# A change to a kernel

A Trainium2 kernel in Tile. Each change is traced through the code before it is run; then its result is given, and at the end why.

## The inputs

From the reference program:

~~~python
kernel_name = 'mk_seq_postln_d2_jaxref_r8_89d953'
~~~

The reference program's inputs, by name, type and shape:

~~~text
L0_attn_x: float32 [32, 256, 128]
L0_attn_w_qkv: float32 [384, 128]
L0_attn_w_out: float32 [128, 128]
L0_attn_b_out: float32 [128]
L0_ffn_W_fc: float32 [512, 128]
L0_ffn_ln_w: float32 [512]
L0_ffn_ln_b: float32 [512]
L0_ffn_W_proj: float32 [128, 512]
L1_attn_ln_g: float32 [128]
L1_attn_ln_b: float32 [128]
L1_attn_W_kv: float32 [128, 256]
L1_attn_W_x: float32 [16, 16]
L1_attn_W_xa: float32 [16, 16]
L1_attn_W_out: float32 [128, 128]
L1_ffn_w_gate: int32 [384, 128]
L1_ffn_w_up: int32 [384, 128]
L1_ffn_w_down: int32 [128, 384]
~~~

## The kernel

This version passes the check below. Lines that stand in the diff are not repeated here, as marked.

~~~python
# ... lines 1 to 3 stand in the diff
import concourse.tile as tile
from concourse import mybir
from concourse.masks import make_identity
from concourse._compat import with_exitstack
F32 = mybir.dt.float32
F32R = mybir.dt.float32r
I32 = mybir.dt.int32
AF = mybir.ActivationFunctionType
ALU = mybir.AluOpType
AX = mybir.AxisListType
PSUM = bass.MemoryType.PSUM
P = 128
D = 128
H = 16
S = 256
NB = 32
# ... lines 20 to 26 stand in the diff
HID1 = 384
NC0 = HID0 // P
NC1 = HID1 // P
# ... lines 30 to 35 stand in the diff
    tc: tile.TileContext,
    x,
    w_qkvT,
    w_outT,
    b_out,
    cos_t,
    sin_t,
    w_fcT,
    ln_w0,
    ln_b0,
    w_projT,
    ln_g1,
    ln_b1,
    w_kv,
    w_xT,
    w_out1,
    w_gateT,
    w_upT,
    w_downT,
    out,
):
    nc = tc.nc
    xv = x.rearrange("(g b p t) d -> g p b t d", g=NG, b=GB, p=P)
# ... lines 59 to 68 stand in the diff
    sm = ctx.enter_context(tc.tile_pool(name="sm", bufs=4))
    X = {}
    def load_x(g):
        X[g] = xpool.tile([P, GT, D], F32, tag="X", name=f"X{g}", bufs=7)
        nc.sync.dma_start(X[g].rearrange("p (b t) d -> p b t d", b=GB), xv[g])
    def cload(name, ap, shape, dt=F32, tag=None):
        t = const.tile(shape, dt, name=name) if tag is None else wk.tile(shape, dt, tag=tag, name=name, bufs=1 if tag in ("t1", "t2", "gt") else 2)
        nc.sync.dma_start(t, ap)
        return t
    load_x(0)
    ident = const.tile([P, P], F32, name="ident")
    make_identity(nc, ident)
    wqkv = cload("wqkv", w_qkvT, [P, 3 * D])
    cosT = cload("cosT", cos_t, [P, 2 * D])
    sinT = cload("sinT", sin_t, [P, 2 * D])
    wout0 = cload("wout0", w_outT, [P, D])
    bout = cload("bout", b_out.rearrange("(o d) -> o d", o=1).broadcast_to([P, D]), [P, D])
    wfc_raw = cload("wfc_raw", w_fcT, [P, HID0], tag="t1")
    wpj_raw = cload("wpj_raw", w_projT.rearrange("(c p) d -> p c d", p=P), [P, NC0, D], tag="t2")
    lnw = cload("lnw", ln_w0.rearrange("(c p) -> p c", p=P), [P, NC0])
    lnb = cload("lnb", ln_b0.rearrange("(c p) -> p c", p=P), [P, NC0])
    lng1 = cload("lng1", ln_g1.rearrange("(p o) -> p o", o=1), [P, 1])
    lnb1 = cload("lnb1", ln_b1.rearrange("(p o) -> p o", o=1), [P, 1])
    wkv = cload("wkv", w_kv, [P, 2 * D])
    wx = cload("wx", w_xT.rearrange("(o h) g -> o (h g)", o=1).broadcast_to([P, H * H]), [P, H * H])
    wout1 = cload("wout1", w_out1, [P, D])
    wg_i = cload("wg_i", w_gateT, [P, HID1], I32, tag="xhi")
    wu_i = cload("wu_i", w_upT, [P, HID1], I32, tag="xlo")
    wd_i = cload("wd_i", w_downT.rearrange("(c p) d -> p c d", p=P), [P, NC1, D], I32, tag="gt")
    ones = const.tile([P, P], F32, name="ones")
    nc.vector.memset(ones, 1.0)
    nhalf = const.tile([P, 1], F32, name="nhalf")
    nc.vector.memset(nhalf, -0.5)
    zero8 = const.tile([8, P], F32, name="zero8")
# ... lines 103 to 109 stand in the diff
                t[3:P:16, 1].bitcast(F32).rearrange("p c (x t) -> p (c x) t", t=P),
                ones[0:8].unsqueeze(1).broadcast_to([8, 4 * GT, P]),
            )
            QKB[l, i] = t
    V0 = [const.tile([P, GW, H, 32], F32, name=f"V0_{i}") for i in range(2)]
    for t in V0:
        nc.gpsimd.memset(t, 0.0)
        for c in range(4):
            nc.gpsimd.memset(t[:, :, 4 * c : 4 * c + 4, 9 * (c % 2) + 8 : 9 * (c % 2) + 9], 1.0)
    V1 = [const.tile([P, GW, 4, VW], F32, name=f"V1_{i}") for i in range(2)]
    for t in V1:
        nc.gpsimd.memset(t[:, :, :, D : D + 1], 1.0)
    def ternary(raw, n, name):
# ... lines 123 to 134 stand in the diff
        nc.vector.tensor_scalar(pos, raw, th, None, ALU.is_gt)
        nc.vector.scalar_tensor_tensor(q, raw, nth, pos, ALU.is_lt, ALU.subtract)
        nc.vector.tensor_scalar(q, q.bitcast(F32), -1.0, None, ALU.mult)
# ... lines 138 to 144 stand in the diff
        )
    cb = const.tile([P, 1], F32, name="cb")
    nc.vector.tensor_copy(cb, cb_ps[:, 0:1])
    wg = const.tile([P, HID1], F32R, name="wg")
    nc.vector.tensor_copy(wg, wg_i)
    wu = const.tile([P, HID1], F32R, name="wu")
# ... lines 151 to 156 stand in the diff
        nc.gpsimd.tensor_scalar(rstd, mv[:, :, 1], LN_EPS, None, ALU.add)
        nc.gpsimd.tensor_tensor(rstd, rstd, nhalf.broadcast_to([P, n]), ALU.pow)
        nc.gpsimd.tensor_tensor(nb, mv[:, :, 0], rstd, ALU.mult)
        nc.gpsimd.tensor_scalar(nb, nb, -1.0, None, ALU.mult)
        return rstd, nb
    def stats(y, n, nm):
        st = sm.tile([P, n, 6], F32, tag="st", name=f"st{nm}")
        mv = sm.tile([P, n, 2], F32, tag="mv", name=f"mv{nm}")
        for t in range(n):
            nc.vector.bn_stats(st[:, t, :], y[:, t, :])
            nc.vector.bn_aggr(mv[:, t, :], st[:, t, :])
        return rstd_of(mv, n, nm)
# ... lines 169 to 299 stand in the diff
                        q[rr, 1, c, :],
                        start=True,
# ... lines 302 to 329 stand in the diff
                q[rr, 0, c, :],
                start=True,
# ... lines 332 to 343 stand in the diff
                nc.gpsimd.tensor_copy(
                    v0v[:, t, :, 4 * ci : 4 * ci + 4, 9 * ci : 9 * ci + 8], vc[:, t, :, 4 * ci : 4 * ci + 4, :]
                )
# ... lines 347 to 356 stand in the diff
                            v0[:, jt, 8 * cp + 4 * ci + r, :],
                            es[2 * cp + ci, r][:, jt, :],
                            start=(ci == 0 and jt == 0),
                            stop=(ci == 1 and jt == 1),
                            tile_position=(0, 32 * r),
                        )
            nc.scalar.copy(oT[:, cp, :], po)
# ... lines 364 to 594 stand in the diff
]
def _layout(inputs):
    import numpy as np
    perm = np.concatenate([8 * h + np.array([0, 2, 4, 6, 1, 3, 5, 7]) for h in range(H)])
    w = np.asarray(inputs["L0_attn_w_qkv"])
    rows = np.concatenate([perm, D + perm, 2 * D + np.arange(D)])
    inv = np.float32(1.0) / np.float32(10000.0) ** (np.arange(0, 8, 2, dtype=np.float32) / np.float32(8))
    ang = np.outer(np.arange(S, dtype=np.float32), inv.astype(np.float32)).astype(np.float32)
    cs, sn = np.cos(ang).astype(np.float32), np.sin(ang).astype(np.float32)
    cos8 = np.tile(np.concatenate([cs, cs], axis=1), (1, H))
    sin8 = np.tile(np.concatenate([-sn, sn], axis=1), (1, H))
    a = {
        "x": np.asarray(inputs["L0_attn_x"]).reshape(NB * S, D),
        "w_qkvT": w[rows].T,
        "w_outT": np.asarray(inputs["L0_attn_w_out"]).T,
        "b_out": inputs["L0_attn_b_out"],
        "cos_t": cos8.reshape(P, 2 * D),
        "sin_t": sin8.reshape(P, 2 * D),
        "w_fcT": np.asarray(inputs["L0_ffn_W_fc"]).T,
        "ln_w0": inputs["L0_ffn_ln_w"],
        "ln_b0": inputs["L0_ffn_ln_b"],
        "w_projT": np.asarray(inputs["L0_ffn_W_proj"]).T,
        "ln_g1": inputs["L1_attn_ln_g"],
        "ln_b1": inputs["L1_attn_ln_b"],
        "w_kv": inputs["L1_attn_W_kv"],
        "w_xT": np.asarray(inputs["L1_attn_W_x"]).T,
        "w_out1": inputs["L1_attn_W_out"],
        "w_gateT": np.asarray(inputs["L1_ffn_w_gate"]).T,
        "w_upT": np.asarray(inputs["L1_ffn_w_up"]).T,
        "w_downT": np.asarray(inputs["L1_ffn_w_down"]).T,
    }
    return {k: np.ascontiguousarray(v) for k, v in a.items()}
def kernel(**inputs):
    import numpy as np
    import concourse.bacc as bacc
    from concourse.bass_utils import run_bass_kernel_spmd
    laid = _layout(inputs)
    nc = bacc.Bacc("TRN2", target_bir_lowering=False, num_devices=1)
    arrays, args = {}, []
    for name in _NAMES:
        a = laid[name]
        arrays[f"in_{name}"] = a
        args.append(nc.dram_tensor(f"in_{name}", a.shape, mybir.dt.from_np(a.dtype), kind="ExternalInput").ap())
    args.append(nc.dram_tensor("out_0", (NB * S, D), F32, kind="ExternalOutput").ap())
    with tile.TileContext(nc) as tc:
        fused_kernel(tc, *args)
    r = run_bass_kernel_spmd(nc, [arrays], core_ids=[0])
    return np.asarray(r.results[0]["out_0"]).reshape(NB, S, D)
~~~

## The check

Each version is built for the chip and then run in the instruction-level simulator with its race detector on. The run must end, and the outputs must be finite and agree with the reference within bounds. A version can fail by a data race, a semaphore race, a deadlock, NaN or inf, wrong values, a read of memory that it has not written, or a refusal by the build. The simulator fills memory that was never written with NaN and refuses most reads of bytes that still belong to an earlier tile. Tile gives a tile its slot at its first write; tiles of one tag take their slots in the order in which the code first writes them, while other ready work may be reordered; a deadlock over slots is found when the kernel is built.

## Change 1, to the kernel above

~~~diff
--- before.py
+++ after.py
@@ -1,3 +1,4 @@
+import heapq
 import math
 from contextlib import ExitStack
 import concourse.bass as bass
@@ -20,7 +21,6 @@
 GB = 2
 NG = NB // GB
 GW = 2
-NQK = 2
 GT = GW * GB
 TOK = GT * P
 HID0 = 512
@@ -30,6 +30,9 @@
 SCALE = 1.0 / 127.0
 LN_EPS = 1e-5
 VW = 129
+ACT_HEADS = (3, 7, 11, 15)
+T_PREP0, T_MAX0, T_ATT0, T_POST0, T_FFN0 = 0.0, 22.0, 41.25, 60.0, 86.0
+T_PREP1, T_MAX1, T_ATT1, T_POST1, T_FFN1 = 116.0, 131.5, 148.75, 169.5, 200.0
 @with_exitstack
 def fused_kernel(
     ctx: ExitStack,
@@ -59,10 +62,7 @@
     ov = out.rearrange("(g b p t) d -> g p b t d", g=NG, b=GB, p=P)
     const = ctx.enter_context(tc.tile_pool(name="const", bufs=1))
     xpool = ctx.enter_context(tc.tile_pool(name="xpool", bufs=1))
-    psA = ctx.enter_context(tc.tile_pool(name="psA", bufs=2, space=PSUM))
-    psB = ctx.enter_context(tc.tile_pool(name="psB", bufs=2, space=PSUM))
-    psC = ctx.enter_context(tc.tile_pool(name="psC", bufs=2, space=PSUM))
-    psM = ctx.enter_context(tc.tile_pool(name="psM", bufs=2, space=PSUM))
+    ps = ctx.enter_context(tc.tile_pool(name="ps", bufs=8, space=PSUM))
     wk = ctx.enter_context(tc.tile_pool(name="wk", bufs=2))
     ep = ctx.enter_context(tc.tile_pool(name="ep", bufs=6))
     qkp = ctx.enter_context(tc.tile_pool(name="qkp", bufs=3))
@@ -103,7 +103,7 @@
     nc.vector.memset(zero8, 0.0)
     QKB = {}
     for l in range(2):
-        for i in range(NQK):
+        for i in range(2):
             t = const.tile([P, 2, 4, TOK], F32R, name=f"QK{l}_{i}")
             nc.gpsimd.memset(t.bitcast(F32), 0.0)
             nc.sync.dma_start(
@@ -123,12 +123,12 @@
         q = const.tile([P, n], F32R, name=name)
         rs = sm.tile([P, 1], F32, name=name + "_rs")
         nc.vector.tensor_reduce(rs, raw, AX.X, ALU.add, apply_absolute_value=True)
-        ps = psM.tile([P, 512], F32, tag="m", name=name + "_ps")
-        nc.tensor.matmul(ps[:, 0:1], ones, rs, start=True, stop=True)
+        pt = ps.tile([P, 512], F32, tag="p", name=name + "_ps")
+        nc.tensor.matmul(pt[:, 0:1], ones, rs, start=True, stop=True)
         th = sm.tile([P, 1], F32, name=name + "_th")
         nth = sm.tile([P, 1], F32, name=name + "_nth")
         cnt = float(P * n)
-        nc.vector.tensor_scalar(th, ps[:, 0:1], 1.0 / cnt, 1e-6, ALU.mult, ALU.add)
+        nc.vector.tensor_scalar(th, pt[:, 0:1], 1.0 / cnt, 1e-6, ALU.mult, ALU.add)
         nc.vector.tensor_scalar(nth, th, -0.5, None, ALU.mult)
         nc.vector.tensor_scalar(th, th, 0.5, None, ALU.mult)
         pos = wk.tile([P, n], F32, tag="hn", name=name + "_pos", bufs=1)
@@ -138,7 +138,7 @@
         return q
     wfc = ternary(wfc_raw, HID0, "wfc")
     wpj = ternary(wpj_raw.rearrange("p c d -> p (c d)"), HID0, "wpj").rearrange("p (c d) -> p c d", c=NC0)
-    cb_ps = psM.tile([P, 512], F32, tag="m", name="cb_ps")
+    cb_ps = ps.tile([P, 512], F32, tag="p", name="cb_ps")
     for c in range(NC0):
         nc.tensor.matmul(
             cb_ps[:, 0:1], wpj[:, c, :].bitcast(F32), lnb[:, c : c + 1], start=(c == 0), stop=(c == NC0 - 1)
@@ -151,6 +151,8 @@
     nc.vector.tensor_copy(wu, wu_i)
     wd = const.tile([P, NC1, D], F32, name="wd")
     nc.vector.tensor_copy(wd, wd_i)
+    def bank(nm):
+        return ps.tile([P, TOK], F32, tag="p", name=nm)
     def rstd_of(mv, n, nm):
         rstd = sm.tile([P, n], F32, tag="rstd", name=f"rstd{nm}")
         nb = sm.tile([P, n], F32, tag="nb", name=f"nb{nm}")
@@ -169,131 +171,116 @@
     def normalise(dst, y, rstd, nb, n):
         for t in range(n):
             nc.scalar.activation(dst[:, t, :], y[:, t, :], AF.Identity, bias=nb[:, t : t + 1], scale=rstd[:, t : t + 1])
-    def psm(nm, n=TOK):
-        return psM.tile([P, n], F32, tag="m", name=nm)
     def transposes(src, n, nm):
-        ps = psm(f"tp{nm}", n * P)
+        pt = bank(f"tp{nm}")
         for t in range(n):
-            nc.tensor.transpose(ps[:, t * P : (t + 1) * P], src[:, t, :], ident)
-        return ps
-    QK = {}
-    VV = {}
-    ACC = {}
+            nc.tensor.transpose(pt[:, t * P : (t + 1) * P], src[:, t, :], ident)
+        return pt[:, 0 : n * P]
+    def split(pt, thi, tlo, nm, bufs):
+        hi = wk.tile([P, TOK], F32R, tag=thi, name=f"hi{nm}", bufs=bufs)
+        lo = wk.tile([P, TOK], F32R, tag=tlo, name=f"lo{nm}", bufs=bufs)
+        nc.scalar.copy(hi, pt)
+        nc.vector.tensor_tensor(lo, pt, hi.bitcast(F32), ALU.subtract)
+        return hi, lo
+    def xs(b):
+        o = GW * (b % GB)
+        return X[b // GB][:, o : o + GW, :]
+    QK, VV, ACC = {}, {}, {}
     def stack(l, g, hi, lo):
-        q = QKB[l, g % NQK]
+        q = QKB[l, g % 2]
         for b in range(GB):
             QK[l, GB * g + b] = q[:, :, :, b * S : (b + 1) * S]
         nc.sync.dma_start(
             q[3:P:16, 0].bitcast(F32).rearrange("p c (x t) -> p (c x) t", t=P),
             zero8.unsqueeze(1).broadcast_to([8, 4 * GT, P]),
         )
-        for c in range(4):
-            rows = slice(32 * c, 32 * c + 32)
-            for w in range(2):
-                for s_ in range(3):
-                    src = lo if s_ == 2 - w else hi
-                    nc.sync.dma_start(q[s_:P:4, w, c, :].bitcast(F32), src[w][rows].bitcast(F32))
-            yield
+        for w in range(2):
+            for c in range(4):
+                rows = slice(32 * c, 32 * c + 32)
+                for s in range(3):
+                    src = lo if s == 2 - w else hi
+                    nc.sync.dma_start(q[s:P:4, w, c, :].bitcast(F32), src[w][rows].bitcast(F32))
+                yield 0.7
+    def load(g):
+        load_x(g)
+        yield 0
     def prep0(g):
         nm = f"p{g}"
-        x4 = X[g]
-        pt = transposes(x4, GT, nm)
+        pt = transposes(X[g], GT, nm)
         xT = wk.tile([P, TOK], F32, tag="xT", name=f"xT{nm}")
         nc.scalar.copy(xT, pt)
-        yield
+        yield 2
         t1 = wk.tile([P, 2, TOK], F32, tag="t1", name=f"t1{nm}", bufs=1)
         t2 = wk.tile([P, 2, TOK], F32, tag="t2", name=f"t2{nm}", bufs=1)
-        for w in range(2):
-            ps = psm(f"pqk{nm}_{w}")
+        sn3 = sinT.rearrange("p (h e d) -> p h e d", e=2, d=4)
+        for w in range(3):
+            pj = bank(f"pj{nm}_{w}")
             for t in range(GT):
-                nc.tensor.matmul(
-                    ps[:, t * D : (t + 1) * D],
-                    xT[:, t * P : (t + 1) * P],
-                    wqkv[:, w * D : (w + 1) * D],
-                    start=True,
-                    stop=True,
-                )
-            ps2 = ps.rearrange("p (b k) -> p b k", b=GB)
+                ts_ = slice(t * P, (t + 1) * P)
+                nc.tensor.matmul(pj[:, ts_], xT[:, ts_], wqkv[:, w * D : (w + 1) * D], start=True, stop=True)
+            if w == 2:
+                v = wk.tile([P, GT, D], F32, tag="v0", name=f"v{nm}")
+                nc.scalar.copy(v.rearrange("p t d -> p (t d)"), pj)
+                VV[0, g] = v
+                yield 2
+                continue
+            pj2 = pj.rearrange("p (b k) -> p b k", b=GB)
             nc.vector.tensor_tensor(
-                t1[:, w].rearrange("p (b k) -> p b k", b=GB),
-                ps2,
-                cosT.unsqueeze(1).broadcast_to([P, GB, S]),
-                ALU.mult,
+                t1[:, w].rearrange("p (b k) -> p b k", b=GB), pj2, cosT.unsqueeze(1).broadcast_to([P, GB, S]), ALU.mult
             )
-            ps3 = ps2.rearrange("p b (h e d) -> p b h e d", e=2, d=4)
+            pj3 = pj2.rearrange("p b (h e d) -> p b h e d", e=2, d=4)
             t23 = t2[:, w].rearrange("p (b h e d) -> p b h e d", b=GB, e=2, d=4)
-            sn3 = sinT.rearrange("p (h e d) -> p h e d", e=2, d=4)
             for e in range(2):
                 nc.vector.tensor_tensor(
                     t23[:, :, :, e, :],
-                    ps3[:, :, :, 1 - e, :],
+                    pj3[:, :, :, 1 - e, :],
                     sn3[:, :, e, :].unsqueeze(1).broadcast_to([P, GB, 2 * H, 4]),
                     ALU.mult,
                 )
             nc.gpsimd.tensor_tensor(t1[:, w], t1[:, w], t2[:, w], ALU.add)
-            yield
-        pv = psm(f"pv{nm}")
-        for t in range(GT):
-            nc.tensor.matmul(
-                pv[:, t * D : (t + 1) * D],
-                xT[:, t * P : (t + 1) * P],
-                wqkv[:, 2 * D : 3 * D],
-                start=True,
-                stop=True,
-            )
-        v = wk.tile([P, GT, D], F32, tag="v0", name=f"v{nm}")
-        nc.scalar.copy(v.rearrange("p t d -> p (t d)"), pv)
-        VV[0, g] = v
-        yield
-        hi = wk.tile([P, 2, TOK], F32R, tag="qhi", name=f"qhi{nm}", bufs=1)
-        lo = wk.tile([P, 2, TOK], F32R, tag="qlo", name=f"qlo{nm}", bufs=1)
+            yield 2
+        his, los = [], []
         for w in range(2):
-            pt = psm(f"qT{nm}_{w}")
-            for t in range(GT):
-                nc.tensor.transpose(pt[:, t * P : (t + 1) * P], t1[:, w, t * P : (t + 1) * P], ident)
-            nc.scalar.copy(hi[:, w], pt)
-            nc.vector.tensor_tensor(lo[:, w], pt, hi[:, w].bitcast(F32), ALU.subtract)
-            yield
-        yield from stack(0, g, [hi[:, 0], hi[:, 1]], [lo[:, 0], lo[:, 1]])
+            pt = transposes(t1[:, w].rearrange("p (t d) -> p t d", d=P), GT, f"{nm}q{w}")
+            hi, lo = split(pt, f"qhi{w}", f"qlo{w}", f"{nm}q{w}", 1)
+            his.append(hi)
+            los.append(lo)
+            yield 1.5
+        yield from stack(0, g, his, los)
     def prep1(g):
         nm = f"r{g}"
         x4 = X[g]
         xn = wk.tile([P, GT, D], F32, tag="xn", name=f"xn{nm}", bufs=1)
         rstd, nb = stats(x4, GT, nm)
-        yield
+        yield 2
         normalise(xn, x4, rstd, nb, GT)
-        yield
+        yield 2
         pt = transposes(xn, GT, nm)
         hT = wk.tile([P, TOK], F32, tag="xT", name=f"hT{nm}")
         nc.scalar.activation(hT, pt, AF.Identity, bias=lnb1, scale=lng1)
-        yield
-        ps = psm(f"pq{nm}")
-        nc.tensor.matmul(ps, wkv[:, 0:D], hT, start=True, stop=True)
-        hi = wk.tile([P, TOK], F32R, tag="qhi1", name=f"qhi{nm}", bufs=1)
-        lo = wk.tile([P, TOK], F32R, tag="qlo1", name=f"qlo{nm}", bufs=1)
-        nc.scalar.copy(hi, ps)
-        nc.vector.tensor_tensor(lo, ps, hi.bitcast(F32), ALU.subtract)
-        yield
-        yield from stack(1, g, [hi, hi], [lo, lo])
-        pv = psm(f"pv{nm}")
+        yield 1.5
+        pq = bank(f"pq{nm}")
+        nc.tensor.matmul(pq, wkv[:, 0:D], hT, start=True, stop=True)
+        hi, lo = split(pq, "qhi2", "qlo2", f"{nm}q", 1)
+        yield 1
+        pv = bank(f"pv{nm}")
         for t in range(GT):
-            nc.tensor.matmul(
-                pv[:, t * D : (t + 1) * D], hT[:, t * P : (t + 1) * P], wkv[:, D : 2 * D], start=True, stop=True
-            )
+            ts_ = slice(t * P, (t + 1) * P)
+            nc.tensor.matmul(pv[:, ts_], hT[:, ts_], wkv[:, D : 2 * D], start=True, stop=True)
         v = wk.tile([P, GT, D], F32, tag="v1", name=f"v{nm}")
         nc.scalar.copy(v.rearrange("p t d -> p (t d)"), pv)
         VV[1, g] = v
-        yield
+        yield 1
+        yield from stack(1, g, [hi, hi], [lo, lo])
     def maxes(l, b):
         nm = f"{l}_{b}"
         q = QK[l, b]
-        M = sm.tile([P, GW, H], F32, tag="M", name=f"M{nm}")
+        M = sm.tile([P, GW, H], F32, tag=f"M{l}", name=f"M{nm}", bufs=2)
         for c in range(4):
             for r in range(4):
-                h = 4 * c + r
                 rr = slice(32 * r, 32 * r + 32)
-                pa = psA.tile([P, 2, S], F32, tag="a", name=f"pa{nm}_{h}")
-                for it in range(2):
+                pa = bank(f"pa{nm}_{c}{r}").rearrange("p (t k) -> p t k", t=GW)
+                for it in range(GW):
                     nc.tensor.matmul(
                         pa[:, it, :],
                         q[rr, 0, c, it * P : (it + 1) * P],
@@ -302,28 +289,27 @@
                         stop=True,
                         tile_position=(32 * r, 0),
                     )
-                nc.vector.tensor_reduce(M[:, :, h], pa, AX.X, ALU.max)
-                yield
-        MN = sm.tile([P, GW, H, 2], F32R, tag="MN", name=f"MN{nm}")
+                nc.vector.tensor_reduce(M[:, :, 4 * c + r], pa, AX.X, ALU.max)
+                yield 1
+        MN = sm.tile([P, GW, H, 2], F32R, tag=f"MN{l}", name=f"MN{nm}", bufs=2)
         nc.vector.tensor_scalar(MN[:, :, :, 0], M, -1.0, None, ALU.mult)
-        nc.vector.scalar_tensor_tensor(
-            MN[:, :, :, 1], M, -1.0, MN[:, :, :, 0].bitcast(F32), ALU.mult, ALU.subtract
-        )
-        pm = psm(f"pm{nm}", S)
+        nc.vector.scalar_tensor_tensor(MN[:, :, :, 1], M, -1.0, MN[:, :, :, 0].bitcast(F32), ALU.mult, ALU.subtract)
+        yield 0.7
+        pm = bank(f"pm{nm}")
         for t in range(GW):
             nc.tensor.transpose(
                 pm[0:32, t * P : (t + 1) * P], MN[:, t].rearrange("p h x -> p (h x)").bitcast(F32), ident
             )
         mT = sm.tile([32, S], F32R, tag="mT", name=f"mT{nm}", bufs=2)
-        nc.scalar.copy(mT, pm[0:32, :])
+        nc.scalar.copy(mT, pm[0:32, 0:S])
         for c in range(4):
             nc.sync.dma_start(q[3:P:16, 0, c, :].bitcast(F32), mT[8 * c : 8 * c + 8, :].bitcast(F32))
-        yield
+        yield 0
     def expo(l, b, c, r, scale):
         q = QK[l, b]
         rr = slice(32 * r, 32 * r + 32)
-        pb = psB.tile([P, 2, S], F32, tag="b", name=f"pb{l}_{b}_{c}{r}")
-        for jt in range(2):
+        pb = bank(f"pb{l}_{b}_{c}{r}").rearrange("p (t k) -> p t k", t=GW)
+        for jt in range(GW):
             nc.tensor.matmul(
                 pb[:, jt, :],
                 q[rr, 1, c, jt * P : (jt + 1) * P],
@@ -332,12 +318,13 @@
                 stop=True,
                 tile_position=(32 * r, 0),
             )
-        e = ep.tile([P, 2, S], F32, tag=f"e{l}", name=f"e{l}_{b}_{c}{r}", bufs=9 if l == 0 else 3)
+        e = ep.tile([P, GW, S], F32, tag=f"e{l}", name=f"e{l}_{b}_{c}{r}", bufs=9 if l == 0 else 3)
         nc.scalar.activation(e, pb, AF.Exp, scale=scale)
         return e
     def attend0(b):
         v0 = V0[b % 2]
-        vc = VV[0, b // GB][:, GW * (b % GB) : GW * (b % GB) + GW, :].rearrange("p t (cp x d) -> p t cp x d", cp=2, d=8)
+        o = GW * (b % GB)
+        vc = VV[0, b // GB][:, o : o + GW, :].rearrange("p t (cp x d) -> p t cp x d", cp=2, d=8)
         v0v = v0.rearrange("p t (cp x) k -> p t cp x k", cp=2)
         for ci in range(2):
             for t in range(GW):
@@ -347,10 +334,10 @@
         oT = wk.tile([P, 2, S], F32, tag="oT", name=f"oT{b}")
         ACC[0, b] = oT
         es = {}
-        def flush(cp):
-            po = psC.tile([P, S], F32, tag="c", name=f"po{b}_{cp}")
+        def weigh(cp):
+            po = bank(f"po{b}_{cp}")[:, 0:S]
             for ci in range(2):
-                for jt in range(2):
+                for jt in range(GW):
                     for r in range(4):
                         nc.tensor.matmul(
                             po[32 * r : 32 * r + 32, :],
@@ -364,231 +351,227 @@
         for c in range(4):
             for r in range(4):
                 es[c, r] = expo(0, b, c, r, 1.0 / math.sqrt(8.0))
+                yield 0.5
                 if r == 0 and c == 2:
-                    flush(0)
-                yield
-        flush(1)
-        yield
+                    weigh(0)
+                yield 0.5
+        yield 0.5
+        weigh(1)
+        yield 0
     def post0(b):
         nm = f"q{b}"
         oT = ACC.pop((0, b))
-        x2 = X[b // GB][:, GW * (b % GB) : GW * (b % GB) + GW, :]
         xb = wk.tile([P, GW, D], F32, tag="xb", name=f"xb{nm}", bufs=1)
-        nc.gpsimd.tensor_tensor(xb, x2, bout.unsqueeze(1).broadcast_to([P, GW, D]), ALU.add)
+        nc.gpsimd.tensor_tensor(xb, xs(b), bout.unsqueeze(1).broadcast_to([P, GW, D]), ALU.add)
         otok = wk.tile([P, GW, D], F32, tag="otok", name=f"otok{nm}")
-        tp = psm(f"ot{nm}").rearrange("p (a k) -> p a k", k=P)
-        for it in range(2):
+        tp = bank(f"ot{nm}").rearrange("p (a k) -> p a k", k=P)
+        for it in range(GW):
             for cp in range(2):
                 nc.tensor.transpose(tp[:, 2 * it + cp, :], oT[:, cp, it * P : (it + 1) * P], ident)
         tpv = tp.rearrange("p a (r k) -> p a r k", k=32)
-        rd = sm.tile([P, 4, 2, 4], F32, tag="rd0", name=f"rd{nm}")
+        rd = sm.tile([P, 2, 4, 4], F32, tag="rd0", name=f"rd{nm}")
         ov4 = otok.rearrange("p t (cp k) -> p (t cp) k", cp=2)
         for ci in range(2):
-            nc.vector.reciprocal(rd[:, :, ci, :], tpv[:, :, :, 9 * ci + 8])
+            nc.vector.reciprocal(rd[:, ci], tpv[:, :, :, 9 * ci + 8])
             nc.vector.tensor_tensor(
                 ov4[:, :, 32 * ci : 32 * ci + 32].rearrange("p a (r d) -> p a r d", d=8),
                 tpv[:, :, :, 9 * ci : 9 * ci + 8],
-                rd[:, :, ci, :].unsqueeze(3).broadcast_to([P, 4, 4, 8]),
+                rd[:, ci].unsqueeze(3).broadcast_to([P, 4, 4, 8]),
                 ALU.mult,
             )
-        yield
+        yield 2
         yield from outproj(b, otok, wout0, xb, nm)
     def outproj(b, otok, w, res, nm):
-        x2 = X[b // GB][:, GW * (b % GB) : GW * (b % GB) + GW, :]
+        x2 = xs(b)
         pt = transposes(otok, GW, nm + "o")
-        oTT = wk.tile([P, S], F32, tag="xT", name=f"oTT{nm}")
+        oTT = wk.tile([P, S], F32, tag="oTT", name=f"oTT{nm}")
         nc.scalar.copy(oTT, pt)
-        yield
-        py = psm(f"py{nm}", S).rearrange("p (t d) -> p t d", d=D)
+        yield 1.5
+        py = bank(f"py{nm}")[:, 0:S].rearrange("p (t d) -> p t d", d=D)
         for t in range(GW):
             nc.tensor.matmul(py[:, t, :], oTT[:, t * P : (t + 1) * P], w, start=True, stop=True)
         y = wk.tile([P, GW, D], F32, tag="y2", name=f"y{nm}")
         nc.vector.tensor_tensor(y, py, res, ALU.add)
-        yield
+        yield 0.5
         rstd, nb = stats(y, GW, nm)
-        yield
+        yield 2
         normalise(x2, y, rstd, nb, GW)
-        yield
-    def split_T(x4, nm):
-        pt = transposes(x4, GT, nm)
-        hi = wk.tile([P, TOK], F32R, tag="xhi", name=f"xhi{nm}")
-        lo = wk.tile([P, TOK], F32R, tag="xlo", name=f"xlo{nm}")
-        nc.scalar.copy(hi, pt)
-        nc.vector.tensor_tensor(lo, pt, hi.bitcast(F32), ALU.subtract)
-        return hi, lo
+        yield 0
     def ffn0(g):
         nm = f"f{g}"
         x4 = X[g]
-        hi, lo = split_T(x4, nm)
-        yield
+        hi, lo = split(transposes(x4, GT, nm), "xhi", "xlo", nm, 2)
+        yield 2
         hn = wk.tile([P, GT, HID0], F32, tag="hn", name=f"hn{nm}", bufs=1)
         for t in range(GT):
-            ph = psm(f"ph{nm}_{t}", HID0)
+            ph = bank(f"ph{nm}_{t}")
             nc.tensor.matmul(ph, hi[:, t * P : (t + 1) * P], wfc, start=True, stop=False)
             nc.tensor.matmul(ph, lo[:, t * P : (t + 1) * P], wfc, start=False, stop=True)
             nc.scalar.activation(hn[:, t, :], ph, AF.Gelu)
-        yield
-        st = sm.tile([P, GT, 6], F32, tag="st", name=f"st{nm}")
-        mv = sm.tile([P, GT, 2], F32, tag="mv", name=f"mv{nm}")
+        yield 1
+        rs = []
         for t in range(GT):
-            nc.vector.bn_stats(st[:, t, :], hn[:, t, :])
-            nc.vector.bn_aggr(mv[:, t, :], st[:, t, :])
-            yield
-        rstd, nb = rstd_of(mv, GT, nm)
-        yield
-        for t in range(GT):
-            normalise(hn[:, t : t + 1, :], hn[:, t : t + 1, :], rstd[:, t : t + 1], nb[:, t : t + 1], 1)
-            yield
-        pp = psC.tile([P, TOK], F32, tag="c", name=f"pp{nm}")
-        for c in range(NC0):
-            pt = transposes(hn[:, :, c * P : (c + 1) * P], GT, f"{nm}_{c}")
-            hh = wk.tile([P, TOK], F32R, tag="xhi", name=f"hh{nm}_{c}")
-            hl = wk.tile([P, TOK], F32R, tag="xlo", name=f"hl{nm}_{c}")
-            nc.scalar.activation(hh, pt, AF.Copy, scale=lnw[:, c : c + 1])
-            nc.vector.scalar_tensor_tensor(hl, pt, lnw[:, c : c + 1], hh.bitcast(F32), ALU.mult, ALU.subtract)
-            nc.tensor.matmul(pp, wpj[:, c, :], hh, start=(c == 0), stop=False)
-            nc.tensor.matmul(pp, wpj[:, c, :], hl, start=False, stop=(c == NC0 - 1))
-            yield
+            rs.append(stats(hn[:, t : t + 1, :], 1, f"{nm}_{t}"))
+            if t >= 2:
+                normalise(hn[:, t - 2 : t - 1, :], hn[:, t - 2 : t - 1, :], *rs[t - 2], 1)
+            yield 1
+        for t in range(GT - 2, GT):
+            yield 0.5
+            normalise(hn[:, t : t + 1, :], hn[:, t : t + 1, :], *rs[t], 1)
+        yield 1.5
         yT = wk.tile([P, GT, P], F32, tag="gt", name=f"yT{nm}", bufs=1)
+        hs = {}
+        for c in range(NC0 + 1):
+            if c < NC0:
+                pt = transposes(hn[:, :, c * P : (c + 1) * P], GT, f"{nm}_{c}")
+                hh = wk.tile([P, TOK], F32R, tag="xhi", name=f"hh{nm}_{c}")
+                hl = wk.tile([P, TOK], F32R, tag="xlo", name=f"hl{nm}_{c}")
+                nc.scalar.activation(hh, pt, AF.Copy, scale=lnw[:, c : c + 1])
+                nc.vector.scalar_tensor_tensor(hl, pt, lnw[:, c : c + 1], hh.bitcast(F32), ALU.mult, ALU.subtract)
+                hs[c] = (hh, hl)
+            if c == 1:
+                pp = bank(f"pp{nm}")
+            if c > 0:
+                for i, h in enumerate(hs.pop(c - 1)):
+                    nc.tensor.matmul(
+                        pp, wpj[:, c - 1, :], h, start=(c == 1 and i == 0), stop=(c == NC0 and i == 1)
+                    )
+            yield 1.5
         nc.scalar.activation(yT.rearrange("p t d -> p (t d)"), pp, AF.Identity, bias=cb)
-        yield
+        yield 1
         pt = transposes(yT, GT, nm + "y")
         y = wk.tile([P, GT, D], F32, tag="y", name=f"y{nm}", bufs=1)
         nc.vector.tensor_tensor(y, pt.rearrange("p (t d) -> p t d", d=D), x4, ALU.add)
-        yield
+        yield 0.5
         rstd, nb = stats(y, GT, nm + "y")
-        yield
+        yield 2
         normalise(x4, y, rstd, nb, GT)
-        yield
+        yield 0
     def attend1(b):
-        v = VV[1, b // GB][:, GW * (b % GB) : GW * (b % GB) + GW, :]
-        acc = wk.tile([P, GW, D], F32, tag="acc", name=f"acc{b}")
-        ACC[1, b] = acc
+        o = GW * (b % GB)
+        v4 = VV[1, b // GB][:, o : o + GW, :].rearrange("p t (g d) -> p t g d", d=8)
+        acc = [wk.tile([P, GW, D], F32, tag=f"acc{i}", name=f"acc{i}_{b}") for i in range(2)]
+        ACC[1, b] = acc[0]
         wx4 = wx.rearrange("p (h g) -> p h g", h=H)
-        v4 = v.rearrange("p t (g d) -> p t g d", d=8)
-        k = [0]
-        def make_v(c):
-            vv = V1[c % 2]
-            for jt in range(2):
-                for hh in range(4):
+        es = {}
+        def expand(c):
+            for jt in range(GW):
+                for r in range(4):
                     nc.gpsimd.tensor_tensor(
-                        vv[:, jt, hh, 0:D].rearrange("p (g d) -> p g d", d=8),
+                        V1[c % 2][:, jt, r, 0:D].rearrange("p (g d) -> p g d", d=8),
                         v4[:, jt],
-                        wx4[:, 4 * c + hh, :].unsqueeze(2).broadcast_to([P, H, 8]),
+                        wx4[:, 4 * c + r, :].unsqueeze(2).broadcast_to([P, H, 8]),
                         ALU.mult,
                     )
-            return vv
-        vvs = {0: make_v(0), 1: make_v(1)}
-        yield
-        pend = []
-        def flush(c, r, e):
-            h = 4 * c + r
-            pd = psC.tile([P, 2, S], F32, tag="c", name=f"pd{b}_{h}")
-            for it in range(2):
-                for jt in range(2):
+        def weigh(h):
+            e = es.pop(h)
+            pd = bank(f"pd{b}_{h}").rearrange("p (t k) -> p t k", t=GW)
+            for it in range(GW):
+                for jt in range(GW):
                     nc.tensor.matmul(
                         pd[:, it, 0:VW],
                         e[:, jt, it * P : (it + 1) * P],
-                        vvs[c][:, jt, r, :],
+                        V1[(h // 4) % 2][:, jt, h % 4, :],
                         start=(jt == 0),
                         stop=(jt == 1),
                     )
-            rd = sm.tile([P, 2], F32, tag="rd", name=f"rd{b}_{h}")
+            rd = sm.tile([P, GW], F32, tag="rd", name=f"rd{b}_{h}")
             nc.vector.reciprocal(rd, pd[:, :, D])
-            for it in range(2):
-                a = acc[:, it, :]
+            if h in ACT_HEADS:
+                tmp = acc[1]
+                if h != ACT_HEADS[0]:
+                    tmp = wk.tile([P, GW, D], F32, tag="tmp", name=f"tmp{b}_{h}")
+                for it in range(GW):
+                    nc.scalar.activation(tmp[:, it, :], pd[:, it, 0:D], AF.Copy, scale=rd[:, it : it + 1])
+                if h != ACT_HEADS[0]:
+                    nc.gpsimd.tensor_tensor(acc[1], acc[1], tmp, ALU.add)
+                return
+            for it in range(GW):
+                a = acc[0][:, it, :]
                 if h == 0:
                     nc.vector.tensor_scalar(a, pd[:, it, 0:D], rd[:, it : it + 1], None, ALU.mult)
                 else:
                     nc.vector.scalar_tensor_tensor(a, pd[:, it, 0:D], rd[:, it : it + 1], a, ALU.mult, ALU.add)
-        for c in range(4):
-            for r in range(4):
-                e = expo(1, b, c, r, 1.0)
-                if pend:
-                    flush(*pend.pop())
-                if r == 1 and c >= 1 and c + 1 < 4:
-                    vvs[c + 1] = make_v(c + 1)
-                pend.append((c, r, e))
-                yield
-        flush(*pend.pop())
-        yield
+        expand(0)
+        yield 1
+        expand(1)
+        yield 1
+        for h in range(H):
+            es[h] = expo(1, b, h // 4, h % 4, 1.0)
+            yield 0.3
+            if h > 0:
+                weigh(h - 1)
+            if h in (4, 8):
+                expand(h // 4 + 1)
+            yield 0.7
+        weigh(H - 1)
+        if ACT_HEADS:
+            nc.gpsimd.tensor_tensor(acc[0], acc[0], acc[1], ALU.add)
+        yield 0
     def post1(b):
-        nm = f"s{b}"
-        x2 = X[b // GB][:, GW * (b % GB) : GW * (b % GB) + GW, :]
-        yield from outproj(b, ACC.pop((1, b)), wout1, x2, nm)
+        yield from outproj(b, ACC.pop((1, b)), wout1, xs(b), f"s{b}")
     def ffn1(g):
         nm = f"h{g}"
         x4 = X[g]
-        hi, lo = split_T(x4, nm)
-        yield
+        hi, lo = split(transposes(x4, GT, nm), "xhi", "xlo", nm, 2)
+        yield 2
         hn = wk.tile([P, NC1, TOK], F32, tag="hn", name=f"hn{nm}", bufs=1)
-        hs = [hn[:, c, :] for c in range(NC1)]
         for c in range(NC1):
             cs = slice(c * P, (c + 1) * P)
-            pg = psm(f"pg{nm}_{c}")
+            pg = bank(f"pg{nm}_{c}")
             nc.tensor.matmul(pg, wg[:, cs], hi, start=True, stop=False)
             nc.tensor.matmul(pg, wg[:, cs], lo, start=False, stop=True)
-            nc.scalar.activation(hs[c], pg, AF.Silu, scale=SCALE)
-        yield
+            nc.scalar.activation(hn[:, c, :], pg, AF.Silu, scale=SCALE)
+        yield 1.5
         for c in range(NC1):
             cs = slice(c * P, (c + 1) * P)
-            pu = psm(f"pu{nm}_{c}")
+            pu = bank(f"pu{nm}_{c}")
             nc.tensor.matmul(pu, wu[:, cs], hi, start=True, stop=False)
             nc.tensor.matmul(pu, wu[:, cs], lo, start=False, stop=True)
-            nc.vector.scalar_tensor_tensor(hs[c], pu, SCALE, hs[c], ALU.mult, ALU.mult)
-            yield
-        py = psC.tile([P, GT, D], F32, tag="c", name=f"py{nm}")
+            nc.vector.scalar_tensor_tensor(hn[:, c, :], pu, SCALE, hn[:, c, :], ALU.mult, ALU.mult)
+            yield 1
+        yield 0.5
+        py = bank(f"py{nm}").rearrange("p (t d) -> p t d", d=D)
         for t in range(GT):
             for c in range(NC1):
                 nc.tensor.matmul(
-                    py[:, t, :], hs[c][:, t * P : (t + 1) * P], wd[:, c, :], start=(c == 0), stop=(c == NC1 - 1)
+                    py[:, t, :], hn[:, c, t * P : (t + 1) * P], wd[:, c, :], start=(c == 0), stop=(c == NC1 - 1)
                 )
-            if t % 2 == 1 and t < GT - 1:
-                yield
+            yield 0.7
         y = wk.tile([P, GT, D], F32, tag="y", name=f"y{nm}", bufs=1)
         nc.vector.scalar_tensor_tensor(y, py, SCALE, x4, ALU.mult, ALU.add)
-        yield
+        yield 0.3
         rstd, nb = stats(y, GT, nm)
-        yield
+        yield 2
         normalise(y, y, rstd, nb, GT)
         nc.sync.dma_start(ov[g], y.rearrange("p (b t) d -> p b t d", b=GB))
-        yield
-    def ld(g):
-        load_x(g)
-        yield
-    events = []
-    def plan(gen, n, start, dur):
-        gs = [None]
-        def step(last):
-            if gs[0] is None:
-                gs[0] = gen()
-            if last:
-                for _ in gs[0]:
-                    pass
-            else:
-                next(gs[0], None)
-        for i in range(n):
-            events.append((start + (i + 0.5) * dur / n, len(events), step, i == n - 1))
+        yield 0
+    tasks = []
     for g in range(NG):
-        T = 2.0 * g
+        T = 32.0 * g
         if g > 0:
-            plan(lambda g=g: ld(g), 1, T - 0.25, 0.1)
-        plan(lambda g=g: prep0(g), 10, T, 1.9)
-        plan(lambda g=g: ffn0(g), 19, T + 5.75, 1.15)
-        plan(lambda g=g: prep1(g), 9, T + 7.0, 1.1)
-        plan(lambda g=g: ffn1(g), 9, T + 12.95, 0.75)
+            tasks.append((T - 8, load, g))
+        tasks += [(T + T_PREP0, prep0, g), (T + T_FFN0, ffn0, g), (T + T_PREP1, prep1, g), (T + T_FFN1, ffn1, g)]
         for o in range(GB):
-            b = GB * g + o
-            plan(lambda b=b: maxes(0, b), 17, T + o + 2.0, 1.0)
-            plan(lambda b=b: attend0(b), 17, T + o + 3.15, 1.0)
-            plan(lambda b=b: post0(b), 5, T + o + 4.2, 0.4)
-            plan(lambda b=b: maxes(1, b), 17, T + o + 8.2, 1.0)
-            plan(lambda b=b: attend1(b), 18, T + o + 9.35, 1.0)
-            plan(lambda b=b: post1(b), 4, T + o + 10.45, 0.4)
-    events.sort(key=lambda e: (e[0], e[1]))
-    with tc.manual_schedule():
-        for _, _, step, last in events:
-            step(last)
+            b, To = GB * g + o, T + 16.0 * o
+            tasks += [
+                (To + T_MAX0, maxes, 0, b),
+                (To + T_ATT0, attend0, b),
+                (To + T_POST0, post0, b),
+                (To + T_MAX1, maxes, 1, b),
+                (To + T_ATT1, attend1, b),
+                (To + T_POST1, post1, b),
+            ]
+    heap = [(t[0], i, t[1], t[2:]) for i, t in enumerate(tasks)]
+    heapq.heapify(heap)
+    n = len(heap)
+    while heap:
+        t, _, fn, args = heapq.heappop(heap)
+        gen = fn(*args) if args is not None else fn
+        d = next(gen, None)
+        if d is not None:
+            n += 1
+            heapq.heappush(heap, (t + d, n, gen, None))
 _NAMES = [
     "x", "w_qkvT", "w_outT", "b_out", "cos_t", "sin_t", "w_fcT", "ln_w0", "ln_b0", "w_projT",
     "ln_g1", "ln_b1", "w_kv", "w_xT", "w_out1", "w_gateT", "w_upT", "w_downT",
~~~

### Trace

1. Hunks in order.
 - `heapq`, time constants and `ACT_HEADS` arrive; `NQK` becomes a literal 2.
 - psA, psB, psC and psM (2 buffers each) become one pool `ps`, 8 buffers, tag "p".
 - `ternary` and `cb_ps` move to that pool; `bank` and `split` are added.
 - `prep0`: tags qhi/qlo of [P,2,TOK] become qhi0, qhi1, qlo0, qlo1 of [P,TOK]. `prep1`: qhi1/qlo1 become qhi2/qlo2, and `stack` moves after the V copy.
 - `maxes`: tags M and MN (4 buffers) become M0/M1 and MN0/MN1 (2 each).
 - `outproj`: `oTT` leaves tag xT for a new tag "oTT".
 - `ffn0`: per-tile stats, and matmuls one step late through `hs`.
 - `attend1`: acc becomes acc0 and acc1, tag "tmp" is added, V expansion moves to its own steps, and heads 3, 7, 11, 15 scale on ScalarE.
 - The event list under `tc.manual_schedule()` becomes a heap of generators without it.

2. PSUM space. A bank tile is 512 × 4 = 2048 B, exactly one bank, and 8 buffers give 8 banks = 16 KiB. `pd[:, it, 0:VW]` reaches columns 0..128 and 256..384 of one bank, so it stays inside. PSUM fits.

3. PSUM slots. Does holding `pp` starve the pool? It is first written at c=1 and last read by the yT activation after c=4, about 6 units later. Other tasks take banks meanwhile. Their accessors precede later first writes in trace order, and slots come from a free pool, so seven remain usable. The old psC had the same shape with two slots. No cycle appears.

4. SBUF space. Growth against the old code: oTT 2 × 1024 = 2048 B; acc1 2048 B; tmp 2048 B. The q splits, M and MN keep their sums. Growth is 6144 B, and every pool is open at once, so does the total still fit?

5. const, bytes per partition: ident 512, wqkv 1536, cosT+sinT 2048, wout0+bout 1024, four small 128, wkv 1024, wx 1024, wout1 512, ones 512, nhalf 32, zero8 512, QKB 4 × 16384 = 65536, V0 2 × 4096 = 8192, V1 2 × 4128 = 8256, wfc+wpj 4096, cb 32, wg+wu+wd 4608. Sum 99584. xpool: 7 × 2048 = 14336. Running 113920.

6. wk: t1 4096, t2 4096, gt 2048, xhi 4096, xlo 4096, hn 8192, xT 4096, v0 4096, v1 4096, qhi0/qhi1/qlo0/qlo1 8192, qhi2/qlo2 4096, xn 2048, oT 4096, xb 1024, otok 2048, oTT 2048, y2 2048, y 2048, acc0 2048, acc1 2048, tmp 2048. Sum 72704. Running 186624.

7. ep: e0 9 × 2048 plus e1 3 × 2048 = 24576. Running 211200. sm: st 384, mv 128, rstd 128, nb 128, M0/M1 512, MN0/MN1 1024, mT 2048, rd0 512, rd 128, and the ternary scalars 384 to 768. Sum 5376 to 5760. Total 216576 to 216960 B.

8. The Trainium skill's SBUF page gives 224 KiB active less 16 KiB of descriptor scratch, about 208 KiB = 212992 B. The total is 3584 to 3968 B over. The old total, 6144 B less, is 210432 to 210816 B and fits, which agrees with the passing start. Even with every sm tile at zero padding, about 211200 B outside sm leaves 1792 B, and mT alone takes 2048 B. The pools do not fit.

9. Remaining places: the shared V1 buffers. The heap traces in time order, and const tiles carry no rotation, so the order of traced writes and reads fixes the values. `attend1(b)` starts at t0: `expand(0)` at t0, `expand(1)` at t0+1, head h at t0+2+h, and `weigh(h - 1)` 0.3 later. First trip: `weigh(0)` at t0+3.3 reads V1[0], correct. Middle: `expand(2)` at h=4 comes after `weigh(3)`, t0+6.3, and `expand(3)` at h=8 follows `weigh(7)`, t0+10.3. Both are in order.

10. Last trips: `weigh(13)` at t0+16.3, `weigh(14)` at t0+17.3, `weigh(15)` at t0+18, all reading V1[1]. Batches are spaced by `To = T + 16.0 * o` and `T = 32.0 * g`, so `attend1(b+1)` starts at t0+16 and issues its `expand(1)` at t0+17. That rewrites V1[1] with batch b+1's V under heads 4..7's weights before heads 14 and 15 of batch b read it. The tracked order makes those reads use the new data. Finite wrong values would follow for every batch but the last, were the build to succeed. The next `expand(0)` at t0+16 touches V1[0], whose last reader `weigh(11)` is at t0+14.3, so that one is clean.

11. Other shared state. V0 alternates by `b % 2`; attend0 spans about 16.5, so b+2 at +32 is clear. X has 7 buffers: `load(g+7)` comes at T+216, and ffn1's last X read is about T+209.8, so it closes. ACC[1,b] is popped at +20.75 after attend1's end at +18. VV tags of 2 buffers are consumed well inside 64 units.

12. New operands. The activation reads PSUM with a [P,1] SBUF scale and writes fp32 SBUF, which is legal. `nc.gpsimd.tensor_tensor(acc[1], acc[1], tmp, ALU.add)` touches SBUF only. acc[1] is first written at head 3 by ScalarE (`tmp = acc[1]`), before its first add at head 7. In ffn0, `rs[t]` for t = 0, 1 normalises in the loop and 2, 3 after it, so all four are covered. `pp` gets start at c=1, i=0 and stop at c=4, i=1, which is whole.

13. Weighing. Two faults stand: SBUF over by about 3.5 KiB, met when the pools are placed, and the V1[1] overwrite, met only in a run. The build fault comes first if the usable size is the stated 208 KiB. Were the limit looser, wrong values would be expected. The forecast is a refusal for lack of SBUF space.

Verdict before the run: the build refuses it (chance of passing: 4 in 100).

### Result

The version was refused by the build.

~~~text
ValueError: Not enough space for pool "sm" with 5.625 kb per partition, max_allocated=0 in MemoryType.SB. There was 1.59375 kb per partition left
  Pool allocated at kernel.py:69
  line 623, in kernel: fused_kernel(tc, *args)
~~~

## Trying a fix

Step 8 found this fault. "sm" needs 5.625 kb (5760 B) but 1.59375 kb (1632 B) is left, so 4128 B must go; oTT, acc1 and tmp added 6144 B. Step 10's V1[1] overwrite is mended too: `expand(1)` must follow the previous batch's `weigh(15)` and precede `weigh(4)`.

~~~diff
--- before.py
+++ after.py
@@ -332,5 +332,5 @@
                     v0v[:, t, :, 4 * ci : 4 * ci + 4, 9 * ci : 9 * ci + 8], vc[:, t, :, 4 * ci : 4 * ci + 4, :]
                 )
-        oT = wk.tile([P, 2, S], F32, tag="oT", name=f"oT{b}")
+        oT = wk.tile([P, 2, S], F32, tag="oT", name=f"oT{b}", bufs=1)
         ACC[0, b] = oT
         es = {}
@@ -385,5 +385,5 @@
         x2 = xs(b)
         pt = transposes(otok, GW, nm + "o")
-        oTT = wk.tile([P, S], F32, tag="oTT", name=f"oTT{nm}")
+        oTT = wk.tile([P, S], F32, tag="oTT", name=f"oTT{nm}", bufs=1)
         nc.scalar.copy(oTT, pt)
         yield 1.5
@@ -451,5 +451,5 @@
         o = GW * (b % GB)
         v4 = VV[1, b // GB][:, o : o + GW, :].rearrange("p t (g d) -> p t g d", d=8)
-        acc = [wk.tile([P, GW, D], F32, tag=f"acc{i}", name=f"acc{i}_{b}") for i in range(2)]
+        acc = [wk.tile([P, GW, D], F32, tag=f"acc{i}", name=f"acc{i}_{b}", bufs=2 - i) for i in range(2)]
         ACC[1, b] = acc[0]
         wx4 = wx.rearrange("p (h g) -> p h g", h=H)
@@ -481,5 +481,5 @@
                 tmp = acc[1]
                 if h != ACT_HEADS[0]:
-                    tmp = wk.tile([P, GW, D], F32, tag="tmp", name=f"tmp{b}_{h}")
+                    tmp = wk.tile([P, GW, D], F32, tag="tmp", name=f"tmp{b}_{h}", bufs=1)
                 for it in range(GW):
                     nc.scalar.activation(tmp[:, it, :], pd[:, it, 0:D], AF.Copy, scale=rd[:, it : it + 1])
@@ -494,7 +494,5 @@
                     nc.vector.scalar_tensor_tensor(a, pd[:, it, 0:D], rd[:, it : it + 1], a, ALU.mult, ALU.add)
         expand(0)
-        yield 1
-        expand(1)
-        yield 1
+        yield 2
         for h in range(H):
             es[h] = expo(1, b, h // 4, h % 4, 1.0)
@@ -502,5 +500,5 @@
             if h > 0:
                 weigh(h - 1)
-            if h in (4, 8):
+            if h in (1, 4, 8):
                 expand(h // 4 + 1)
             yield 0.7
~~~

Single slots save 2048 B for oT and 1024 B each for oTT, acc1 and tmp: 5120 B against 4128 B, leaving 992 B. Their traced lives do not overlap: oT spans +8.5 to +18.75 and is next written at +24.5; acc1 ends at +18, before +22.3. `expand(1)` now falls at +3.3, after the previous `weigh(15)` at +2 and before `weigh(4)` at +7.3. An unseen slot cycle or a fault hidden by the refusal remains the risk. Chance of passing: 82 in 100.

The patched version passed the check.

The run confirms that the six edits fit and pass together; it was not run on a chip. The patch cures the lack of space. `bufs=1` gives up a second buffer for `oT`, `oTT`, acc1 and tmp, and `expand(1)` loses its early place. Tag "xT" for `oTT`, as before the change, would save 2048 B instead of 1024 B. No run tested the V1 edits alone, so the overwrite rests on traced order.

## Why change 1 failed

The deciding rule is the message's: a pool must fit in the bytes per partition still free, and all SBUF pools are open together. Before the change `oTT` shared tag "xT", one acc tag served and there was no "tmp", which left 2016 B to spare. "sm" did not grow, because M0/M1 and MN0/MN1 at 2 buffers equal M and MN at 4. It is named because it no longer fits in what is left.

On a chip. The build refuses this version, so no program exists and nothing reaches a chip.

The trace in hindsight. Steps 4 to 8 decided it: growth of 6144 B against the limit.

Step 8, "3584 to 3968 B over", is false: the message gives 5760 − 1632 = 4128 B. Step 13, "over by about 3.5 KiB", is 4.03 KiB. Step 8's "leaves 1792 B" is 1632 B. If the limit is 212992 B, 160 B outside "sm" are missing from the tally, and the old total is 210976 B; the printed lines do not place the 160 B. Step 7's upper figure for "sm", 5760 B, is confirmed.

Step 10's second fault stands in the code, and no run reached it: the next batch's `expand(1)` at t0+17 precedes `weigh(14)` and `weigh(15)`. The patched version lacks it, since `if h in (1, 4, 8):` moves that write to t0+19.3, after t0+18.

To carry over. When a rewrite gives a tile its own tag or splits one accumulator into several, add each new tag's largest tile times its buffers to the total of all open pools and compare that total with the usable bytes. When generators of successive batches overlap, also check when the next batch rewrites a shared constant buffer against the last batch's final reads.
